# Two-stage evacuation of the relative-position query products: PSUM to a row buffer, then placement into the block-diagonal operand, with a new placement semaphore

A Trainium2 kernel in raw Bass, reviewed for correctness before it was run.

## The reference

~~~python
import numpy as np
import jax
import jax.numpy as jnp
def _softmax(x, axis=-1):
    return jax.nn.softmax(x, axis=axis)
def _gelu(x):
    return jax.nn.gelu(x, approximate=True)
def _silu(x):
    return jax.nn.silu(x)
def _sigmoid(x):
    return jax.nn.sigmoid(x)
def _layernorm(x, axis=-1, eps=1e-05):
    m = jnp.mean(x, axis=axis, keepdims=True)
    v = jnp.var(x, axis=axis, keepdims=True)
    return (x - m) / jnp.sqrt(v + eps)
def _scatter_add(tgt, idx, src, axis=0):
    return tgt.at[idx].add(src)
def _segment_sum(src, seg, n):
    return jax.ops.segment_sum(src, seg, n)
kernel_name = 'mk_vit_tower_cls_d1_tok_img768_r4_731d1c'
def setup_inputs(seed: int=0):
    np.random.seed(seed)
    _w = jnp.asarray
    def _rec_inputs():
        import jax
        import jax.numpy as jnp
        _rk = jax.random.key(seed)
        x = 7.57192e-06 + 1.00007 * jax.random.normal(jax.random.fold_in(_rk, 1), (32, 64, 64, 3), jnp.float32)
        cls_tok = 0.02 * jax.random.normal(jax.random.fold_in(_rk, 5), (1, 1, 192), jnp.float32)
        return (x, cls_tok)
    x, cls_tok = _rec_inputs()
    def _L0_tok_setup():
        import jax, jax.numpy as jnp
        import numpy as np
        PATCH_SIZES = (8, 16, 32)
        PROJ_DIM = 192
        C = 3
        def _extract_patches(images, p):
            B, H, W, Cc = images.shape
            nh, nw = (H // p, W // p)
            x = images.reshape(B, nh, p, nw, p, Cc)
            x = x.transpose(0, 1, 3, 2, 4, 5)
            return x.reshape(B, nh * nw, p * p * Cc)
        key = jax.random.key(seed)
        ks = jax.random.split(key, 1 + 2 * len(PATCH_SIZES))
        images = jax.random.normal(ks[0], (64, 224, 224, C), dtype=jnp.float32)
        inp = {'images': images}
        for i, p in enumerate(PATCH_SIZES):
            k_in = p * p * C
            scale = 1.0 / np.sqrt(k_in)
            inp[f'W{i}'] = jax.random.uniform(ks[1 + 2 * i], (k_in, PROJ_DIM), dtype=jnp.float32, minval=-scale, maxval=scale)
            inp[f'b{i}'] = jnp.zeros((PROJ_DIM,), dtype=jnp.float32)
        return inp
    _L0_tok_all = _L0_tok_setup()
    _L0_tok_in = {k: v for k, v in _L0_tok_all.items() if k in ('W0', 'b0', 'W1', 'b1', 'W2', 'b2')}
    del _L0_tok_all
    def _L0_attn_setup():
        import jax, jax.numpy as jnp
        import numpy as np
        B, T, D = (2, 512, 192)
        H, K, V = (8, 64, 96)
        F = 32
        def positional_features(positions, feature_size, seq_length):
            nb = feature_size // 2
            pow_rate = np.exp(np.log(seq_length + 1) / nb).astype(np.float32)
            center_widths = pow_rate ** jnp.arange(1, nb + 1, dtype=jnp.float32) - 1.0
            emb = (center_widths[None, :] > jnp.abs(positions)[:, None]).astype(jnp.float32)
            return jnp.concatenate([emb, jnp.sign(positions)[:, None] * emb], axis=-1)
        def relative_shift(x):
            b, h, t1, t2 = x.shape
            x = jnp.pad(x, ((0, 0), (0, 0), (0, 0), (1, 0)))
            x = x.reshape(b, h, t2 + 1, t1)[:, :, 1:, :].reshape(b, h, t1, t2)
            return x[..., :(t2 + 1) // 2]
        key = jax.random.key(seed)
        ks = jax.random.split(key, 9)
        w = lambda k, shape: jax.random.normal(k, shape, jnp.float32) * 0.02
        return {'x': jax.random.normal(ks[0], (B, T, D), jnp.float32), 'Wq': w(ks[1], (D, H * K)), 'Wk': w(ks[2], (D, H * K)), 'Wv': w(ks[3], (D, H * V)), 'Wrk': w(ks[4], (F, H * K)), 'r_w_bias': w(ks[5], (H, K)), 'r_r_bias': w(ks[6], (H, K)), 'Wo': w(ks[7], (H * V, D)), 'bo': jnp.zeros((D,), jnp.float32)}
    _L0_attn_all = _L0_attn_setup()
    _L0_attn_in = {k: v for k, v in _L0_attn_all.items() if k in ('Wq', 'Wk', 'Wv', 'Wrk', 'r_w_bias', 'r_r_bias', 'Wo', 'bo')}
    del _L0_attn_all
    def _L0_ffn_setup():
        import jax, jax.numpy as jnp
        import numpy as np
        B, S, D_IN, D_HID, D_OUT = (32, 128, 192, 768, 192)
        key = jax.random.key(seed)
        k1, k2, k3, k4 = jax.random.split(key, 4)
        init_k = float(np.sqrt(1.0 / D_IN))
        init_k2 = float(np.sqrt(1.0 / D_HID))
        x = jax.random.normal(k1, (B, S, D_IN), dtype=jnp.float32)
        in_weight = jax.random.uniform(k2, (D_HID, D_IN), dtype=jnp.float32, minval=-init_k, maxval=init_k)
        in_bias = jax.random.uniform(k3, (D_HID,), dtype=jnp.float32, minval=-init_k, maxval=init_k)
        out_weight = jax.random.uniform(k4, (D_HID, D_OUT), dtype=jnp.float32, minval=-init_k2, maxval=init_k2)
        return {'x': x, 'in_weight': in_weight, 'in_bias': in_bias, 'out_weight': out_weight}
    _L0_ffn_all = _L0_ffn_setup()
    _L0_ffn_in = {k: v for k, v in _L0_ffn_all.items() if k in ('in_weight', 'in_bias', 'out_weight')}
    del _L0_ffn_all
    return {'x': x, 'cls_tok': cls_tok, 'L0_tok_W0': _L0_tok_in['W0'], 'L0_tok_b0': _L0_tok_in['b0'], 'L0_tok_W1': _L0_tok_in['W1'], 'L0_tok_b1': _L0_tok_in['b1'], 'L0_tok_W2': _L0_tok_in['W2'], 'L0_tok_b2': _L0_tok_in['b2'], 'L0_attn_Wq': _L0_attn_in['Wq'], 'L0_attn_Wk': _L0_attn_in['Wk'], 'L0_attn_Wv': _L0_attn_in['Wv'], 'L0_attn_Wrk': _L0_attn_in['Wrk'], 'L0_attn_r_w_bias': _L0_attn_in['r_w_bias'], 'L0_attn_r_r_bias': _L0_attn_in['r_r_bias'], 'L0_attn_Wo': _L0_attn_in['Wo'], 'L0_attn_bo': _L0_attn_in['bo'], 'L0_ffn_in_weight': _L0_ffn_in['in_weight'], 'L0_ffn_in_bias': _L0_ffn_in['in_bias'], 'L0_ffn_out_weight': _L0_ffn_in['out_weight']}
def reference(x, cls_tok, L0_tok_W0, L0_tok_b0, L0_tok_W1, L0_tok_b1, L0_tok_W2, L0_tok_b2, L0_attn_Wq, L0_attn_Wk, L0_attn_Wv, L0_attn_Wrk, L0_attn_r_w_bias, L0_attn_r_r_bias, L0_attn_Wo, L0_attn_bo, L0_ffn_in_weight, L0_ffn_in_bias, L0_ffn_out_weight):
    import jax
    import jax.numpy as jnp
    def _L0_tok_ref(images, W0, b0, W1, b1, W2, b2):
        import jax, jax.numpy as jnp
        import numpy as np
        PATCH_SIZES = (8, 16, 32)
        PROJ_DIM = 192
        C = 3
        def _extract_patches(images, p):
            B, H, W, Cc = images.shape
            nh, nw = (H // p, W // p)
            x = images.reshape(B, nh, p, nw, p, Cc)
            x = x.transpose(0, 1, 3, 2, 4, 5)
            return x.reshape(B, nh * nw, p * p * Cc)
        Ws = (W0, W1, W2)
        bs = (b0, b1, b2)
        outs = []
        for p, W, b in zip(PATCH_SIZES, Ws, bs):
            patches = _extract_patches(images, p)
            outs.append(jnp.einsum('bnk,kd->bnd', patches, W) + b)
        return jnp.concatenate(outs, axis=1)
    def _L0_attn_ref(x, Wq, Wk, Wv, Wrk, r_w_bias, r_r_bias, Wo, bo):
        import jax, jax.numpy as jnp
        import numpy as np
        B, T, D = (2, 512, 192)
        H, K, V = (8, 64, 96)
        F = 32
        def positional_features(positions, feature_size, seq_length):
            nb = feature_size // 2
            pow_rate = np.exp(np.log(seq_length + 1) / nb).astype(np.float32)
            center_widths = pow_rate ** jnp.arange(1, nb + 1, dtype=jnp.float32) - 1.0
            emb = (center_widths[None, :] > jnp.abs(positions)[:, None]).astype(jnp.float32)
            return jnp.concatenate([emb, jnp.sign(positions)[:, None] * emb], axis=-1)
        def relative_shift(x):
            b, h, t1, t2 = x.shape
            x = jnp.pad(x, ((0, 0), (0, 0), (0, 0), (1, 0)))
            x = x.reshape(b, h, t2 + 1, t1)[:, :, 1:, :].reshape(b, h, t1, t2)
            return x[..., :(t2 + 1) // 2]
        b, t, _ = x.shape
        q = (x @ Wq).reshape(b, t, H, K).transpose(0, 2, 1, 3) * K ** (-0.5)
        k = (x @ Wk).reshape(b, t, H, K).transpose(0, 2, 1, 3)
        v = (x @ Wv).reshape(b, t, H, V).transpose(0, 2, 1, 3)
        content = jnp.einsum('bhtk,bhsk->bhts', q + r_w_bias[None, :, None, :], k)
        positions = jnp.arange(-t + 1, t, dtype=jnp.float32)
        pos_emb = positional_features(positions, F, t)
        r_k = (pos_emb @ Wrk).reshape(2 * t - 1, H, K)
        rel = jnp.einsum('bhtk,rhk->bhtr', q + r_r_bias[None, :, None, :], r_k)
        rel = relative_shift(rel)
        attn = jax.nn.softmax(content + rel, axis=-1)
        out = jnp.einsum('bhts,bhsv->bhtv', attn, v)
        out = out.transpose(0, 2, 1, 3).reshape(b, t, H * V)
        return out @ Wo + bo
    def _L0_ffn_ref(x, in_weight, in_bias, out_weight):
        import jax, jax.numpy as jnp
        import numpy as np
        B, S, D_IN, D_HID, D_OUT = (32, 128, 192, 768, 192)
        lead = x.shape[:-1]
        xt = x.reshape(-1, in_weight.shape[1])
        h = jax.nn.gelu(jnp.einsum('td,hd->th', xt, in_weight) + in_bias, approximate=False)
        out = jnp.einsum('th,ho->to', h, out_weight)
        return out.reshape(*lead, out_weight.shape[1])
    h = _L0_tok_ref(x, L0_tok_W0, L0_tok_b0, L0_tok_W1, L0_tok_b1, L0_tok_W2, L0_tok_b2)
    h = jnp.concatenate([jnp.broadcast_to(cls_tok, (h.shape[0], 1, h.shape[2])), h], axis=1)
    h = h + _L0_attn_ref(_layernorm(h, axis=-1), L0_attn_Wq, L0_attn_Wk, L0_attn_Wv, L0_attn_Wrk, L0_attn_r_w_bias, L0_attn_r_r_bias, L0_attn_Wo, L0_attn_bo)
    h = h + _L0_ffn_ref(_layernorm(h, axis=-1), L0_ffn_in_weight, L0_ffn_in_bias, L0_ffn_out_weight)
    return h
_drawn_inputs = setup_inputs
def setup_inputs(seed=0):
    import zlib
    import numpy as np
    out = dict(_drawn_inputs(seed))
    spreads = {'L0_tok_b0': (0.0, 0.1),
     'L0_tok_b1': (0.0, 0.1),
     'L0_tok_b2': (0.0, 0.1),
     'L0_attn_bo': (0.0, 0.1)}
    factors = {'cls_tok': 6.264,
     'L0_attn_Wq': 8.0,
     'L0_attn_Wk': 8.0,
     'L0_attn_Wrk': 8.0,
     'L0_attn_r_w_bias': 8.0,
     'L0_attn_r_r_bias': 8.0}
    for name, (base, spread) in spreads.items():
        noise = np.random.default_rng([zlib.crc32(name.encode()), seed]).standard_normal(out[name].shape)
        drawn = base * np.exp(spread * noise) if base else spread * noise
        out[name] = jnp.asarray(drawn.astype(out[name].dtype))
    for name, factor in factors.items():
        out[name] = (out[name] * factor).astype(out[name].dtype)
    return out
~~~

## The kernel before

This version passed the check below.

Parts that the change does not touch are left out, as marked.

~~~python
from contextlib import ExitStack
import numpy as np
import concourse.bass as bass
from concourse import mybir
F32 = mybir.dt.float32
F32R = mybir.dt.float32r
ALU = mybir.AluOpType
ACT = mybir.ActivationFunctionType
AX = mybir.AxisListType
B, IMG, CH = 32, 64, 3
D = 192
H, KD, VD, RF = 8, 64, 96, 32
OC = H * VD // 128
HID = 768
PATCHES = (8, 16, 32)
GRIDS = tuple(IMG // p for p in PATCHES)
FIRST_TOKEN = (1, 1 + GRIDS[0] ** 2, 1 + GRIDS[0] ** 2 + GRIDS[1] ** 2)
T = FIRST_TOKEN[2] + GRIDS[2] ** 2
EPS = 1e-5
QSCALE = KD ** -0.5
KC = 2
DK = D // KC
G = 4
NQ = B // G
NT = G * T
TILE = 114
TILES = [(j * TILE, min(TILE, NT - j * TILE)) for j in range(-(-NT // TILE))]
V_MOVES = [(j, slice(a - t0, b - t0), i, slice(a - i * T, b - i * T)) for j, (t0, rows) in enumerate(TILES)
           for i in range(G) for a, b in [(max(t0, i * T), min(t0 + rows, (i + 1) * T))] if a < b]
HH = H // 2
HALVES = 2 * G
HT = HH * T
J = 4
RG = -(-T // J)
RWIN = 2 * T - 1
OQ = OC // 2 * 4
RBATCH = 4
RBATCHES = -(-RG // RBATCH)
HB = H * G
QM = H * KD // 128
MH = HID // 128
PIX = PATCHES[0] ** 2 * CH
SUB = (PATCHES[2] // PATCHES[0]) ** 2
NB = B * GRIDS[2] ** 2
FINE = GRIDS[0] ** 2
TOK_TILES = ([("fine", i) for i in range(10, 16)] + [("mid", t) for t in range(4)] + [("large", 0)]
             + [("fine", i) for i in range(10)])
TOK_SIZE = {"fine": 0, "mid": 1, "large": 2}
LATE = 5 * G
REST = TOK_TILES.index(("fine", 2))
FIRST_MID, LARGE = TOK_TILES.index(("mid", 0)), TOK_TILES.index(("large", 0))
KA, KB = 128, D - 128
WQ, WK, WV, WIN = 0, H * KD, 2 * H * KD, 2 * H * KD + H * VD
WCOLS = WIN + HID
WIDE_GROUPS = ((WQ, WV), (WV, WIN), (WIN, WCOLS))
RING = 4
PRE_ORDER = ([("xt", k) for k in range(KC)] + [("qk", m) for m in range(4)] + [("qk", 4), ("u", 0), ("qk", 5), ("u", 1)]
             + [("rel", r) for r in range(RBATCHES)] + [("qk", m) for m in range(6, 2 * QM)]
             + [("v", n) for n in range(2 * len(TILES))])
PRE_N = {use: n for n, use in enumerate(PRE_ORDER)}
PRE_USES = len(PRE_ORDER)
POST_WO, POST_XT, POST_UP, POST_DOWN = 0, 3, 5, 5 + MH
POST_USES = POST_DOWN + 3
LAG_SUMS, LAG_PROBS, LAG_VALUES = 1, 2, 3
GELU_SLOT = 6
PLAN = {
# ... lines 67 to 70 left out
    (1, 2): [("xt", 0)],
    (2, 0): [("qk", 0), ("qk", 1)],
    (2, 1): [("qk", 2), ("qk", 3)],
    (2, 2): [("qk", 4), ("u", 0)],
    (3, 0): [("qk", 5)],
    (3, 1): [("u", 1), ("wo", 0)],
    (4, 0): [("wo", 1)],
    (4, 1): [("rel", 0), ("rel", 1)],
    (4, 2): [("wo", 2), ("norm2", 0)],
    (5, 0): [("rel", 2), ("rel", 3), ("norm2", 1)],
    (5, 1): [("rel", 4), ("rel", 5), ("bias", 0)],
    (5, 2): [("x2t", 0)],
    (6, 0): [("qk", 6)],
    (6, 1): [("up", 0), ("up", 1)],
    (6, 2): [("up", 2), ("up", 3)],
    (7, 0): [("up", 4), ("up", 5), ("qk", 7)],
    (7, 1): [("down", 0), ("down", 1)],
    (7, 2): [("down", 2)],
}
PLAN_FIRST = {
# ... lines 91 to 94 left out
    (1, 2): [("xt", 0)],
    (2, 0): [("qk", 0), ("qk", 1)],
    (2, 1): [("qk", 2), ("qk", 3)],
    (2, 2): [("qk", 4)],
    (3, 0): [("u", 0)],
    (3, 1): [("qk", 5)],
    (3, 2): [("u", 1)],
    (4, 0): [("rel", 0), ("rel", 1)],
    (5, 0): [("rel", 2), ("rel", 3), ("bias", 0)],
    (6, 0): [("rel", 4), ("rel", 5)],
    (6, 2): [("qk", 6)],
    (7, 0): [("qk", 7)],
}
PLAN_LAST = {
    (0, 0): [("v", 0)],
    (0, 1): [("v", 1)],
    (1, 0): [("v", 2)],
    (2, 0): [("wo", 0)],
    (3, 0): [("wo", 1)],
    (3, 2): [("wo", 2), ("norm2", 0)],
    (4, 0): [("norm2", 1)],
    (5, 0): [("x2t", 0)],
    (6, 0): [("up", 0), ("up", 1)],
    (6, 1): [("up", 2), ("up", 3)],
    (6, 2): [("up", 4), ("up", 5)],
    (7, 0): [("down", 0)],
    (7, 1): [("down", 1)],
    (7, 2): [("down", 2)],
}
TAIL_WO = {0: 0, 2: 1}
OF_POST = ("wo", "norm2", "x2t", "up", "down")
assert PRE_N["qk", QM - 1] % 2 == PRE_N["u", 0] % 2 == PRE_N["u", 1] % 2 != PRE_N["rel", 0] % 2
assert PRE_USES % 2 == 0 and POST_USES % 2 == 0
def positional_windows():
    nb = RF // 2
    rate = np.exp(np.log(T + 1) / nb).astype(np.float32)
    widths = rate ** np.arange(1, nb + 1, dtype=np.float32) - np.float32(1)
    pos = np.arange(RWIN)[None, :] - np.arange(J)[:, None] - (T - 1)
    inside = (widths[None, :, None] > np.abs(pos)[:, None, :]).astype(np.float32)
    signed = np.sign(pos)[:, None, :] * inside
    return np.concatenate([inside, signed], axis=1).reshape(J * RF, RWIN).astype(np.float32)
def build(nc, ins, out):
    with ExitStack() as ctx:
        def sb(name, shape, dtype=F32):
            return ctx.enter_context(nc.sbuf_tensor(name, shape, dtype))
        def psum(name):
            return ctx.enter_context(nc.psum_tensor(name, [128, 512], F32))
        def sem(name):
            return ctx.enter_context(nc.semaphore(name))
        b_tok = sb("b_tok", [128, 3, D])
        w_hi = sb("w_hi", [128, WCOLS], F32R)
        w_lo = sb("w_lo", [128, WCOLS], F32R)
        w_bhi = sb("w_bhi", [128, WCOLS], F32R)
        w_blo = sb("w_blo", [128, WCOLS], F32R)
        w_rkt = sb("w_rkt", [128, HH, RF])
        rw_bias = sb("rw_bias", [128, QM])
        rr_bias = sb("rr_bias", [128, QM])
        r_diff = sb("r_diff", [128, QM])
        w_o = sb("w_o", [128, OC, D])
        b_o = sb("b_o", [128, D])
        b_in = sb("b_in", [128, MH])
        w_out = sb("w_out", [128, MH, D])
        ident = sb("ident", [128, 128])
        windows = sb("windows", [J * RF, RWIN])
        u_bias = sb("u_bias", [J * RF, H])
        zeros_bf = sb("zeros_bf", [128, 128], mybir.dt.bfloat16)
        neg_half = sb("neg_half", [128, 3])
# ... lines 162 to 165 left out
        w_tok2 = arena_v[0:DK, 0:KC * SUB * D].rearrange("p (k s d) -> p k s d", k=KC, s=SUB)
        arena_r = sb("arena_r", [128, 2 * HB * T])
        rel_sb = arena_r[:, :].rearrange("p (r n t) -> p r n t", r=2, n=HB)
        pix = arena_r[0:DK, 0:KC * SUB * NB].rearrange("p (k s n) -> p k s n", k=KC, s=SUB)
        k_sb = sb("k_sb", [128, 2, QM, NT])
        arena_k = k_sb[:, :, :, :].rearrange("p r m n -> p (r m n)")
        w_tok0 = arena_k[0:DK, 0:KC * D].rearrange("p (k d) -> p k d", k=KC)
        w_tok1 = arena_k[0:DK, KC * D:5 * KC * D].rearrange("p (k s d) -> p k s d", k=KC, s=4)
        arena_p = sb("arena_p", [128, max(3 * RING * HT, len(TOK_TILES) * D)])
        tok_sb = arena_p[:, 0:len(TOK_TILES) * D].rearrange("p (r d) -> p r d", r=len(TOK_TILES))
        hid = sb("hid", [128, MH, NT])
        pix_rest = hid[0:DK, :, :].rearrange("p m n -> p (m n)")[:, 0:KC * (B - LATE) * FINE].rearrange(
            "p (k n) -> p k n", k=KC)
        v_tiles = sb("v_tiles", [128, len(TILES), H * VD])
        h_in = sb("h_in", [128, 2, 3, D])
        h_bo = sb("h_bo", [128, 2, 3, D])
        ln1_stats = sb("ln1_stats", [128, 3, 6])
        ln1_mv = sb("ln1_mv", [128, 3, 2])
        ln1_rstd = sb("ln1_rstd", [128, 3])
        xn = sb("xn", [128, 3, D])
        x_hi = sb("x_hi", [128, NT], F32R)
        x_lo = sb("x_lo", [128, NT], F32R)
        x_b = sb("x_b", [128, NT], F32R)
        q_sb = sb("q_sb", [128, 2, QM, NT])
        u_diag = sb("u_diag", [J * RF, J, H, G, RG])
        pix_late = u_diag[0:DK].rearrange("p j h i g -> p (j h i g)")[:, 0:KC * LATE * FINE].rearrange(
            "p (k n) -> p k n", k=KC)
        st_sb = sb("st_sb", [T, 2, HH, T])
        smax = sb("smax", [T, 2, HH])
        shifted = sb("shifted", [T, 2, HH, T])
        prob, probn, pt_sb = (arena_p[0:T, i * RING * HT:(i + 1) * RING * HT].rearrange(
            "p (r h t) -> p r h t", r=RING, h=HH) for i in range(3))
        psums = sb("psums", [T, RING, HH])
        precip = sb("precip", [T, RING, HH])
        arena_o = sb("arena_o", [128, WCOLS])
        ot_sb = arena_o[:, 0:OC * NT].rearrange("p (c n) -> p c n", c=OC)
        w_a_raw = arena_o[:, 0:WCOLS]
        w_b_raw = q_sb[:, :, :, :].rearrange("p r m n -> p (r m n)")[:, 0:WCOLS]
        h1 = sb("h1", [128, 3, D])
        ln2_stats = sb("ln2_stats", [128, 3, 6])
        ln2_mv = sb("ln2_mv", [128, 3, 2])
        ln2_rstd = sb("ln2_rstd", [128, 3])
        x2 = sb("x2", [128, 3, D])
        x2_hi = sb("x2_hi", [128, NT], F32R)
        x2_lo = sb("x2_lo", [128, NT], F32R)
        x2_b = sb("x2_b", [128, NT], F32R)
        y_sb = sb("y_sb", [128, 3, D])
        s_ps = [psum("s_ps0"), psum("s_ps1")]
        pt_ps, ot_ps = psum("pt_ps"), psum("ot_ps")
        pre_ps = [psum("pre_ps0"), psum("pre_ps1")]
        post_ps = [psum("post_ps0"), psum("post_ps1")]
        tok_ps = [pre_ps[0], pre_ps[1], post_ps[0], post_ps[1], s_ps[0], ot_ps]
        h_dram = nc.dram_tensor("h_scratch", (B, T, D), F32, kind="Internal").ap()
        h_rows = h_dram.rearrange("b t d -> (b t) d")
        out_rows = out.rearrange("b t d -> (b t) d")
        ld = {n: sem("ld_" + n) for n in (
            "w0", "fine", "late", "pix", "w1", "w2", "btok", "qk", "v", "u", "rwb", "o", "in", "bin", "out", "const")}
        tok_mm = sem("tok_mm")
        tok_add = sem("tok_add")
        fine_wr = sem("fine_wr")
        coarse_wr = sem("coarse_wr")
        first_wr = sem("first_wr")
        cls_wr = sem("cls_wr")
        cleared = sem("cleared")
        w_hi_done = sem("w_hi_done")
        w_split = sem("w_split")
        diff_done = sem("diff_done")
        x_hi_done = sem("x_hi_done")
        x2_hi_done = sem("x2_hi_done")
        u_mm = sem("u_mm")
        u_ready = sem("u_ready")
        h_ld = [sem("h_ld0"), sem("h_ld1")]
        hbo_done = sem("hbo_done")
        ln1_step = sem("ln1_step")
        ln2_step = sem("ln2_step")
        ln1_rstd_step = sem("ln1_rstd_step")
        ln2_rstd_step = sem("ln2_rstd_step")
        pre_full = [sem("pre_full0"), sem("pre_full1")]
        pre_evac = [sem("pre_evac0"), sem("pre_evac1")]
        post_full = [sem("post_full0"), sem("post_full1")]
        post_evac = [sem("post_evac0"), sem("post_evac1")]
        st_full = [sem("st_full0"), sem("st_full1")]
        st_evac = [sem("st_evac0"), sem("st_evac1")]
        s_full = [sem("s_full0"), sem("s_full1")]
        s_evac = [sem("s_evac0"), sem("s_evac1")]
        max_done = sem("max_done")
        exp_done = sem("exp_done")
        sum_done = sem("sum_done")
        recip_done = sem("recip_done")
        probn_done = sem("probn_done")
        pt_full, pt_evac = sem("pt_full"), sem("pt_evac")
        ot_full, ot_evac = sem("ot_full"), sem("ot_evac")
        v_moved = sem("v_moved")
        y_out = sem("y_out")
        block = ctx.enter_context(nc.Block())
        def wait(eng, s, value):
            if isinstance(value, int) and value <= 0:
                return
            eng.wait_ge(s, value)
        def pre_count(q, n):
            return q * (PRE_USES // 2) + (n // 2 + 1)
        def post_count(q, n):
            return q * (POST_USES // 2) + (n // 2 + 1)
        def lagged(q, par, slot, lag):
            if slot >= lag:
                return None if isinstance(q, int) and q == NQ else (q, par, slot - lag, q * HALVES + (slot - lag))
            if isinstance(q, int) and q == 0:
                return None
            k = slot - lag + HALVES
# ... lines 275 to 280 left out
        def dense(work, q, par, slot, part, pre, post):
            plan = PLAN if pre and post else PLAN_FIRST if pre else PLAN_LAST
            for kind, n in plan.get((slot, part), ()):
                if kind not in work:
# ... lines 285 to 291 left out
        def rel_copies(par, r):
            bank = pre_ps[PRE_N["rel", r] % 2]
            first = r * RBATCH
            whole = min(RBATCH, T // J - first)
            pairs = [(rel_sb[0:T, par, :, J * first:J * (first + whole)].rearrange("p n (g j) -> p n g j", j=J),
                      bank[0:T, 0:whole * J * HB].rearrange("p (g j n) -> p n g j", g=whole, j=J))]
            if first + whole < min(first + RBATCH, RG):
                js = T - J * (first + whole)
                pairs.append((rel_sb[0:T, par, :, J * (first + whole):T],
# ... lines 301 to 310 left out
        def _(sp):
# ... lines 312 to 328 left out
            sp.dma_start(b_o[:, :], ins["b_o"]).then_inc(ld["const"], 16)
            load_weights("qk", WQ, WV)
            load_weights("v", WV, WIN)
            sp.dma_start(w_o[:, :, :], ins["w_o"]).then_inc(ld["o"], 16)
# ... lines 333 to 341 left out
            def move_values(q, par):
                wait(sp, ot_full, (q - 1) * HALVES + 1)
                for move, (j, rows, img, tokens) in enumerate(V_MOVES):
                    if move == 0 or V_MOVES[move - 1][0] < j:
                        for half in range(2):
                            n = PRE_N["v", 2 * j + half]
                            sp.wait_ge(pre_evac[n % 2], pre_count(q, n))
                    sp.dma_start(v_sb[tokens, par, img].rearrange("p h v -> p (h v)"),
                                 v_tiles[rows, j, :]).then_inc(v_moved, 16)
# ... lines 351 to 384 left out
        def _(pool):
# ... lines 386 to 398 left out
            def bias(q, par, _):
# ... lines 400 to 402 left out
                nc.gpsimd.tensor_tensor(h_bo[:, par], h_in[:, par],
                                        b_o[:, :].unsqueeze(1).to_broadcast([128, 3, D]),
                                        ALU.add).then_inc(hbo_done, 1)
            def rstd(q, step, rstd_step, mv, out):
                pool.wait_ge(step, q * 9 + 6)
                nc.gpsimd.tensor_tensor(out[:, :], mv[:, :, 1], eps[:, :], ALU.add).then_inc(rstd_step, 1)
                pool.wait_ge(rstd_step, 2 * q + 1)
                nc.gpsimd.tensor_tensor(out[:, :], out[:, :], neg_half[:, :], ALU.pow).then_inc(rstd_step, 1)
# ... lines 411 to 437 left out
            pool.wait_ge(tok_mm, len(TOK_TILES))
            nc.gpsimd.memset(u_diag[:, :, :, :, :], 0.0).then_inc(cleared, 1)
            pool.wait_ge(ld["const"], 48)
            bias(0, 0, 0)
# ... lines 442 to 444 left out
        def _(pe):
            def bias_products():
                pe.wait_ge(ld["u"], 32)
                pe.wait_ge(diff_done, 1)
                for j in range(J):
                    for h in range(H):
                        p = KD * (h % 2)
                        bank = (s_ps[1], pt_ps)[h % 2]
                        last = nc.tensor.matmul(bank[j * RF:(j + 1) * RF, h // 2:h // 2 + 1],
                                                w_rkt[p:p + KD, h // 2, :], r_diff[p:p + KD, h // 2:h // 2 + 1],
                                                start=True, stop=True)
# ... lines 456 to 482 left out
            def pre_use(q, n):
                wait(pe, pre_evac[n % 2], q * (PRE_USES // 2) + n // 2)
                return pre_ps[n % 2]
            def xt(q, par, _):
                pe.wait_ge(ln1_step, (q + 1) * 9)
                banks = [pre_use(q, PRE_N["xt", k]) for k in range(KC)]
                for k, (row, rows) in enumerate(((0, KA), (KA, KB))):
                    bank = banks[k]
                    for j, (t0, tokens) in enumerate(TILES):
                        last = nc.tensor.transpose(bank[0:rows, t0:t0 + tokens], xn[0:tokens, j, row:row + rows],
                                                   ident[0:tokens, 0:tokens])
                    last.then_inc(pre_full[PRE_N["xt", k] % 2], 1)
            def qk(q, par, m):
                n = PRE_N["qk", m]
                c = WQ + m * 128
                bank = pre_use(q, n)
                if m == 0:
                    for k in range(KC):
                        pe.wait_ge(pre_evac[PRE_N["xt", k] % 2], pre_count(q, PRE_N["xt", k]))
                passes_of = [(w_hi, x_hi), (w_hi, x_lo), (w_lo, x_hi), (w_bhi, x_b), (w_blo, x_b)]
                for i, (w, x) in enumerate(passes_of):
# ... lines 504 to 506 left out
            def v(q, par, j):
                t0, rows = TILES[j]
                tok = slice(t0, t0 + rows)
                passes_of = [(x_hi, w_hi), (x_hi, w_lo), (x_lo, w_hi), (x_b, w_bhi), (x_b, w_blo)]
                for half in range(2):
                    n = PRE_N["v", 2 * j + half]
                    bank = pre_use(q, n)
                    c = WV + half * HH * VD
                    for i, (x, w) in enumerate(passes_of):
                        last = nc.tensor.matmul(bank[0:rows, 0:HH * VD], x[:, tok], w[:, c:c + HH * VD],
                                                start=(i == 0), stop=(i == len(passes_of) - 1))
                    last.then_inc(pre_full[n % 2], 1)
            def u(q, par, half):
                n = PRE_N["u", half]
                bank = pre_use(q, n)
                m = QM - 2
                pe.wait_ge(pre_evac[PRE_N["qk", m] % 2], pre_count(q, PRE_N["qk", m]))
                nc.tensor.ldweights(zeros_bf[:, :], tile_position=(0, 0))
                p = KD * half
                for hh in range(HH):
                    for j in range(J):
                        count = len(range(j, T, J))
                        o = bank[j * RF:(j + 1) * RF, hh * G * RG:(hh + 1) * G * RG]
                        o = o.rearrange("p (i g) -> p i g", i=G)[:, :, 0:count]
                        qj = q_sb[p:p + KD, par, hh, :].rearrange("p (i t) -> p i t", i=G)[:, :, j::J]
                        last = nc.tensor.matmul(o, w_rkt[p:p + KD, hh, :], qj, start=True, stop=True)
                last.then_inc(pre_full[n % 2], 1)
            def rel(q, par, r):
                n = PRE_N["rel", r]
                bank = pre_use(q, n)
                if r == 0:
                    pe.wait_ge(pre_evac[PRE_N["u", 1] % 2], pre_count(q, PRE_N["u", 1]))
                for g in range(r * RBATCH, min((r + 1) * RBATCH, RG)):
                    js = min(J, T - g * J)
                    c = (g - r * RBATCH) * J * HB
                    last = nc.tensor.matmul(bank[0:T, c:c + js * HB], windows[:, T - 1 - J * g:2 * T - 1 - J * g],
                                            u_diag[:, 0:js, :, :, g].rearrange("p j h i -> p j (h i)"),
                                            start=True, stop=True)
                last.then_inc(pre_full[n % 2], 1)
            def content(where):
                if where is None or where[2] % 2:
                    return
                q, par, k, _ = where
                img, n = k // 2, image(where)[0]
                if k == 0:
                    for m in (2 * QM - 2, 2 * QM - 1):
                        pe.wait_ge(pre_evac[PRE_N["qk", m] % 2], pre_count(q, PRE_N["qk", m]))
                for half in range(2):
                    wait(pe, s_evac[half], n)
                tok = slice(img * T, (img + 1) * T)
                for hh in range(HH):
                    for half in range(2):
                        p = KD * half
                        last = nc.tensor.matmul(s_ps[half][0:T, hh * T:(hh + 1) * T], k_sb[p:p + KD, par, hh, tok],
                                                q_sb[p:p + KD, par, hh, tok], start=True, stop=True)
                        if hh == HH - 1:
                            last.then_inc(st_full[half], 1)
            def scores_transpose(where):
                if where is None:
                    return
                n, half = image(where)
                pe.wait_ge(st_evac[half], n + 1)
                for hh in range(HH):
                    last = nc.tensor.transpose(s_ps[half][0:T, hh * T:(hh + 1) * T], st_sb[:, half, hh, :],
                                               ident[0:T, 0:T])
                last.then_inc(s_full[half], 1)
            def probs_transpose(where):
# ... lines 574 to 577 left out
                wait(pe, pt_evac, a)
                for hh in range(HH):
                    last = nc.tensor.transpose(pt_ps[0:T, hh * T:(hh + 1) * T], probn[:, buf, hh, :], ident[0:T, 0:T])
                last.then_inc(pt_full, 1)
# ... lines 582 to 634 left out
            def down(q, par, j):
# ... lines 636 to 644 left out
                last.then_inc(post_full[n % 2], 1)
            work = {"xt": xt, "qk": qk, "v": v, "u": u, "rel": rel, "wo": wo, "x2t": x2t, "up": up, "down": down}
            def iteration(q, par, pre, post):
                for slot in range(HALVES):
# ... lines 649 to 677 left out
            for name, count in (("o", 16), ("out", 16)):
                pe.wait_ge(ld[name], count)
            passes(pe, iteration, tail)
        @block.scalar
        def _(act):
            def xt(q, par, _):
                for k, (rows, dst) in enumerate(((KA, x_hi), (KB, x_b))):
                    n = PRE_N["xt", k]
                    act.wait_ge(pre_full[n % 2], pre_count(q, n))
                    nc.scalar.copy(dst[0:rows, :], pre_ps[n % 2][0:rows, 0:NT]).then_inc(x_hi_done, 1)
            def qk(q, par, m):
                if m >= QM:
                    return
                n = PRE_N["qk", m]
                act.wait_ge(pre_full[n % 2], pre_count(q, n))
                nc.scalar.activation(q_sb[:, par, m, :], pre_ps[n % 2][:, 0:NT], ACT.Identity,
                                     bias=rw_bias[:, m:m + 1], scale=QSCALE).then_inc(pre_evac[n % 2], 1)
            def v(q, par, j):
                rows = TILES[j][1]
                if j == 0:
                    wait(act, v_moved, q * 16 * len(V_MOVES))
                for half in range(2):
                    n = PRE_N["v", 2 * j + half]
                    act.wait_ge(pre_full[n % 2], pre_count(q, n))
                    nc.scalar.copy(v_tiles[0:rows, j, half * HH * VD:(half + 1) * HH * VD],
                                   pre_ps[n % 2][0:rows, 0:HH * VD]).then_inc(pre_evac[n % 2], 1)
            def rel(q, par, r):
                if r % 2:
                    return
                n = PRE_N["rel", r]
                act.wait_ge(pre_full[n % 2], pre_count(q, n))
                for o, i in rel_copies(par, r):
                    last = nc.scalar.copy(o, i)
                last.then_inc(pre_evac[n % 2], 1)
            def exponentials(where):
                if where is None:
# ... lines 714 to 740 left out
            def up(q, par, m):
                n = POST_UP + m
                act.wait_ge(post_full[n % 2], post_count(q, n))
                nc.scalar.activation(hid[:, m, :], post_ps[n % 2][:, 0:NT], ACT.Gelu,
                                     bias=b_in[:, m:m + 1]).then_inc(post_evac[n % 2], 1)
            work = {"xt": xt, "qk": qk, "v": v, "rel": rel, "x2t": x2t, "up": up}
            def iteration(q, par, pre, post):
                for slot in range(HALVES):
# ... lines 749 to 765 left out
            for i, (kind, t) in enumerate(TOK_TILES):
                if i == LARGE:
                    for name, (c0, c1) in zip(("qk", "v", "in"), WIDE_GROUPS):
                        act.wait_ge(ld[name], 32)
                        nc.scalar.copy(w_hi[:, c0:c1], w_a_raw[:, c0:c1]).then_inc(w_hi_done, 1)
# ... lines 771 to 787 left out
            for kind, n in PRE_ORDER[KC:]:
                if kind in ("qk", "rel"):
                    work[kind](0, 0, n)
            act.wait_ge(ld["bin"], 16)
# ... lines 792 to 794 left out
            passes(act, iteration, tail)
        @block.vector
        def _(dve):
            dve.wait_ge(ld["btok"], 16)
            def add_bias(i):
                dve.wait_ge(tok_mm, i + 1)
                kind = TOK_TILES[i][0]
                nc.vector.tensor_tensor(tok_sb[:, i, :], tok_ps[i % len(tok_ps)][:, 0:D],
                                        b_tok[:, TOK_SIZE[kind], :], ALU.add).then_inc(tok_add, 1)
            def aggregate(q, step, stats, mv):
                dve.wait_ge(step, q * 9 + 3)
                nc.vector.memset(spare[:, :], 0.0)
                for j, (_, rows) in enumerate(TILES):
                    nc.vector.bn_aggr(mv[0:rows, j, :], stats[0:rows, j, :]).then_inc(step, 1)
            def normalize(q, step, rstd_step, src, mv, rstd, dst):
                dve.wait_ge(rstd_step, 2 * (q + 1))
                for j, (_, rows) in enumerate(TILES):
                    nc.vector.tensor_scalar(dst[0:rows, j, :], src[0:rows, j, :], mv[0:rows, j, 0:1],
                                            rstd[0:rows, j:j + 1], ALU.subtract, ALU.mult).then_inc(step, 1)
            def norm1(q, par, part):
                if part == 0:
                    dve.wait_ge(h_ld[par], (q - par) * 24 + 48)
                    for j, (_, rows) in enumerate(TILES):
                        nc.vector.bn_stats(ln1_stats[0:rows, j, :], h_in[0:rows, par, j, :]).then_inc(ln1_step, 1)
                    aggregate(q, ln1_step, ln1_stats, ln1_mv)
                else:
                    normalize(q, ln1_step, ln1_rstd_step, h_in[:, par], ln1_mv, ln1_rstd, xn)
            def xt(q, par, _):
                for k, (src, dst) in enumerate(((x_hi, x_lo[:, :]), (x_b, x_b[KB:2 * KB, :]))):
                    n = PRE_N["xt", k]
                    rows = (KA, KB)[k]
                    dve.wait_ge(x_hi_done, 2 * q + (k + 1))
                    nc.vector.tensor_tensor(dst, pre_ps[n % 2][0:rows, 0:NT], src[0:rows, :].bitcast(F32),
                                            ALU.subtract).then_inc(pre_evac[n % 2], 1)
            def qk(q, par, m):
                if m < QM:
                    return
                n = PRE_N["qk", m]
                dve.wait_ge(pre_full[n % 2], pre_count(q, n))
                nc.vector.tensor_copy(k_sb[:, par, m - QM, :], pre_ps[n % 2][:, 0:NT]).then_inc(pre_evac[n % 2], 1)
            def u(q, par, half):
                n = PRE_N["u", half]
                dve.wait_ge(pre_full[n % 2], pre_count(q, n))
                for j in range(J):
                    count = len(range(j, T, J))
                    rows = slice(j * RF, (j + 1) * RF)
                    heads = slice(half, H, 2)
                    ps = pre_ps[n % 2][rows, 0:HH * G * RG].rearrange("p (h i g) -> p h i g", h=HH, i=G)
                    by_head = u_bias[rows, heads].unsqueeze(2).unsqueeze(3).to_broadcast([RF, HH, G, count])
                    last = nc.vector.tensor_tensor(u_diag[rows, j, heads, :, 0:count], ps[:, :, :, 0:count],
                                                   by_head, ALU.add)
                last.then_inc(pre_evac[n % 2], 1)
            def rel(q, par, r):
                if r % 2 == 0:
                    return
                n = PRE_N["rel", r]
                dve.wait_ge(pre_full[n % 2], pre_count(q, n))
                for o, i in rel_copies(par, r):
                    last = nc.vector.tensor_copy(o, i)
                last.then_inc(pre_evac[n % 2], 1)
            def scores_add(where):
                if where is None or where[2] % 2:
                    return
                q, par, k, _ = where
                img, n = k // 2, image(where)[0]
                if k == 0:
                    for r in (RBATCHES - 2, RBATCHES - 1):
                        dve.wait_ge(pre_evac[PRE_N["rel", r] % 2], pre_count(q, PRE_N["rel", r]))
                for half in range(2):
                    dve.wait_ge(st_full[half], n + 1)
                    rel = rel_sb[0:T, par].rearrange("p (h i) t -> p h i t", i=G)[:, half::2, img, :]
                    nc.vector.tensor_tensor(st_sb[:, half], s_ps[half][0:T, 0:HT].rearrange("p (h t) -> p h t", h=HH),
                                            rel, ALU.add).then_inc(st_evac[half], 1)
            def scores_shift(where):
                if where is None:
                    return
                a, (n, half) = where[3], image(where)
                ps = s_ps[half][0:T, 0:HT].rearrange("p (h t) -> p h t", h=HH)
                dve.wait_ge(s_full[half], n + 1)
                nc.vector.reduce_max(smax[:, half], ps, AX.X).then_inc(max_done, 1)
                dve.wait_ge(max_done, a + 1)
                nc.vector.tensor_tensor(shifted[:, half], ps, smax[:, half].unsqueeze(2).to_broadcast([T, HH, T]),
                                        ALU.subtract).then_inc(s_evac[half], 1)
            def prob_sums(where):
                if where is None:
                    return
                a, buf = where[3], ring(where)
                dve.wait_ge(exp_done, a + 1)
                nc.vector.reduce_sum(psums[:, buf], prob[:, buf], AX.X).then_inc(sum_done, 1)
                dve.wait_ge(sum_done, a + 1)
                nc.vector.reciprocal(precip[:, buf], psums[:, buf]).then_inc(recip_done, 1)
            def wo(q, par, j):
                rows = TILES[j][1]
                n = POST_WO + j
                if j == 0:
                    dve.wait_ge(hbo_done, q + 1)
                dve.wait_ge(post_full[n % 2], post_count(q, n))
                nc.vector.tensor_tensor(h1[0:rows, j, :], post_ps[n % 2][0:rows, 0:D], h_bo[0:rows, par, j, :],
                                        ALU.add).then_inc(post_evac[n % 2], 1)
                dve.wait_ge(post_evac[n % 2], post_count(q, n))
                nc.vector.bn_stats(ln2_stats[0:rows, j, :], h1[0:rows, j, :]).then_inc(ln2_step, 1)
            def norm2(q, par, part):
                if part == 0:
# ... lines 898 to 900 left out
            def x2t(q, par, _):
                for k, (src, dst) in enumerate(((x2_hi, x2_lo[:, :]), (x2_b, x2_b[KB:2 * KB, :]))):
                    n = POST_XT + k
                    rows = (KA, KB)[k]
                    dve.wait_ge(x2_hi_done, 2 * q + (k + 1))
                    nc.vector.tensor_tensor(dst, post_ps[n % 2][0:rows, 0:NT], src[0:rows, :].bitcast(F32),
                                            ALU.subtract).then_inc(post_evac[n % 2], 1)
            def down(q, par, j):
                rows = TILES[j][1]
                n = POST_DOWN + j
                if j == 0:
                    dve.wait_ge(y_out, q * 48 + 16)
                dve.wait_ge(post_full[n % 2], post_count(q, n))
                nc.vector.tensor_tensor(y_sb[0:rows, j, :], post_ps[n % 2][0:rows, 0:D], h1[0:rows, j, :],
                                        ALU.add).then_inc(post_evac[n % 2], 1)
            work = {"norm1": norm1, "xt": xt, "qk": qk, "u": u, "rel": rel, "wo": wo, "norm2": norm2,
                    "x2t": x2t, "down": down}
            def iteration(q, par, pre, post):
# ... lines 919 to 935 left out
            for i in range(len(TOK_TILES)):
                if i == FIRST_MID:
                    dve.wait_ge(ld["u"], 32)
                    dve.wait_ge(ld["rwb"], 16)
                    nc.vector.tensor_tensor(r_diff[:, :], rr_bias[:, :], rw_bias[:, :],
                                            ALU.subtract).then_inc(diff_done, 1)
                if i == LARGE + 1:
                    dve.wait_ge(u_mm, 1)
                    for half, bank in enumerate((s_ps[1], pt_ps)):
                        last = nc.vector.tensor_copy(u_bias[:, half::2], bank[:, 0:HH])
                    last.then_inc(u_ready, 1)
                add_bias(i)
            dve.wait_ge(cleared, 1)
            norm1(0, 0, 0)
            norm1(0, 0, 1)
            xt(0, 0, 0)
            dve.wait_ge(cleared, 3)
            for kind, n in PRE_ORDER[KC:]:
                if kind != "v":
                    work[kind](0, 0, n)
            passes(dve, iteration, tail)
def kernel(x, cls_tok, L0_tok_W0, L0_tok_b0, L0_tok_W1, L0_tok_b1, L0_tok_W2, L0_tok_b2, L0_attn_Wq, L0_attn_Wk,
# ... lines 958 to 994 left out
    for name, value in arrays.items():
        value = np.ascontiguousarray(value)
        feeds[f"in_{name}"] = value
        ins[name] = nc.dram_tensor(f"in_{name}", value.shape, mybir.dt.from_np(value.dtype), kind="ExternalInput").ap()
    out = nc.dram_tensor("out_h", (B, T, D), F32, kind="ExternalOutput").ap()
# ... lines 1000 to 1003 left out
~~~

## The change

The `u` products are taken out of their PSUM bank by two wide vector adds into a new SBUF buffer `u_rows`, instead of four 32-partition adds that write straight into `u_diag`. The bank is handed back to the tensor engine as soon as those adds finish. Four SBUF copies then place each 32-row group into its diagonal block. A new semaphore, `u_placed`, tells the tensor engine when both halves of `u_diag` are ready for the `rel` products.

~~~diff
--- before.py
+++ after.py
@@ -122,9 +122,9 @@
     (7, 2): [("down", 2)],
 }
 TAIL_WO = {0: 0, 2: 1}
 OF_POST = ("wo", "norm2", "x2t", "up", "down")
-assert PRE_N["qk", QM - 1] % 2 == PRE_N["u", 0] % 2 == PRE_N["u", 1] % 2 != PRE_N["rel", 0] % 2
+assert PRE_N["qk", QM - 1] % 2 == PRE_N["u", 0] % 2 and T % J == 1
 assert PRE_USES % 2 == 0 and POST_USES % 2 == 0
 def positional_windows():
     nb = RF // 2
     rate = np.exp(np.log(T + 1) / nb).astype(np.float32)
@@ -189,8 +189,9 @@
         q_sb = sb("q_sb", [128, 2, QM, NT])
         u_diag = sb("u_diag", [J * RF, J, H, G, RG])
         pix_late = u_diag[0:DK].rearrange("p j h i g -> p (j h i g)")[:, 0:KC * LATE * FINE].rearrange(
             "p (k n) -> p k n", k=KC)
+        u_rows = sb("u_rows", [J * RF, HH, G, RG])
         st_sb = sb("st_sb", [T, 2, HH, T])
         smax = sb("smax", [T, 2, HH])
         shifted = sb("shifted", [T, 2, HH, T])
         prob, probn, pt_sb = (arena_p[0:T, i * RING * HT:(i + 1) * RING * HT].rearrange(
@@ -232,8 +233,9 @@
         diff_done = sem("diff_done")
         x_hi_done = sem("x_hi_done")
         x2_hi_done = sem("x2_hi_done")
         u_mm = sem("u_mm")
+        u_placed = sem("u_placed")
         u_ready = sem("u_ready")
         h_ld = [sem("h_ld0"), sem("h_ld1")]
         hbo_done = sem("hbo_done")
         ln1_step = sem("ln1_step")
@@ -534,9 +536,9 @@
             def rel(q, par, r):
                 n = PRE_N["rel", r]
                 bank = pre_use(q, n)
                 if r == 0:
-                    pe.wait_ge(pre_evac[PRE_N["u", 1] % 2], pre_count(q, PRE_N["u", 1]))
+                    pe.wait_ge(u_placed, 2 * (q + 1))
                 for g in range(r * RBATCH, min((r + 1) * RBATCH, RG)):
                     js = min(J, T - g * J)
                     c = (g - r * RBATCH) * J * HB
                     last = nc.tensor.matmul(bank[0:T, c:c + js * HB], windows[:, T - 1 - J * g:2 * T - 1 - J * g],
@@ -834,17 +836,21 @@
                 nc.vector.tensor_copy(k_sb[:, par, m - QM, :], pre_ps[n % 2][:, 0:NT]).then_inc(pre_evac[n % 2], 1)
             def u(q, par, half):
                 n = PRE_N["u", half]
                 dve.wait_ge(pre_full[n % 2], pre_count(q, n))
+                heads = slice(half, H, 2)
+                ps = pre_ps[n % 2][:, 0:HH * G * RG].rearrange("p (h i g) -> p h i g", h=HH, i=G)
+                for rows, g0, g1 in ((slice(0, J * RF), 0, T // J), (slice(0, RF), T // J, RG)):
+                    by_head = u_bias[rows, heads].unsqueeze(2).unsqueeze(3).to_broadcast(
+                        [rows.stop, HH, G, g1 - g0])
+                    last = nc.vector.tensor_tensor(u_rows[rows, :, :, g0:g1], ps[rows, :, :, g0:g1], by_head, ALU.add)
+                last.then_inc(pre_evac[n % 2], 1)
+                dve.wait_ge(pre_evac[n % 2], pre_count(q, n))
                 for j in range(J):
                     count = len(range(j, T, J))
                     rows = slice(j * RF, (j + 1) * RF)
-                    heads = slice(half, H, 2)
-                    ps = pre_ps[n % 2][rows, 0:HH * G * RG].rearrange("p (h i g) -> p h i g", h=HH, i=G)
-                    by_head = u_bias[rows, heads].unsqueeze(2).unsqueeze(3).to_broadcast([RF, HH, G, count])
-                    last = nc.vector.tensor_tensor(u_diag[rows, j, heads, :, 0:count], ps[:, :, :, 0:count],
-                                                   by_head, ALU.add)
-                last.then_inc(pre_evac[n % 2], 1)
+                    last = nc.vector.tensor_copy(u_diag[rows, j, heads, :, 0:count], u_rows[rows, :, :, 0:count])
+                last.then_inc(u_placed, 1)
             def rel(q, par, r):
                 if r % 2 == 0:
                     return
                 n = PRE_N["rel", r]
~~~

## The check

The check is the build for the chip, then a run in the instruction-level simulator with its race detector on. The run must end, and the outputs must be finite and agree with the reference within bounds. The ways it can end:

A. it passes
B. a data race: two accesses to the same memory (SBUF, PSUM or DRAM) that nothing orders, a PSUM bank conflict among them
C. a semaphore race: a wait that different increments can meet, or an increment or clear that is not ordered with a wait and can change what the wait sees
D. deadlock or hang: instructions wait on each other for ever, whether the build finds the cycle, the simulator stops, or the run times out
E. NaN or inf turns up in an output or on the way
F. wrong values: finite, but they differ from the reference by more than the check allows
G. a read of memory that was never written or still holds another tile's data, or an access out of bounds
H. the build refuses the kernel: no space, an operand or instruction that the hardware rules do not allow, or a check of the builder such as low-precision accumulation
I. the chip stops the program with an error

## The review, before the run

Constants: T=85, J=4, RG=22, T//J=21, HH=4, G=4, QM=4, PRE_USES=24. The `PRE_ORDER` positions are qk4=6, u0=7, qk5=8, u1=9, rel0=10. The new assert holds, since qk3 (5) and u0 (7) are both odd and 85 % 4 is 1.

**PSUM reads.** `count` is 22 for j=0 and 21 for j=1..3. The first add reads partitions 0:128 with g 0:21, and the second reads partitions 0:32 with g 21:22. That is exactly what the matmuls wrote, so no unwritten PSUM is read. Column 352 of 512 is the last one used.

**`u_rows` reads.** Copy j=0 reads g 0:22 on rows 0:32, covered by both adds. The other copies read g 0:21, covered by the first add. No unwritten byte is read.

**Read after write on `u_rows`.** Both instructions are on the vector engine, so program order alone is not enough. The code waits with `dve.wait_ge(pre_evac[n % 2], pre_count(q, n))` on the increment of the second add. The first add is covered by in-order completion, which the old `last.then_inc` pattern also relied on. `wo` already uses the same self-wait with `post_evac`.

**Can another increment meet that wait?** Uses of one bank alternate strictly: use n+2 is filled only after `pre_use` sees n evacuated. The next evacuations of bank 1 (u1, then rel1) are on the vector engine, later in its own program. The wait is met only by its own increment.

**`u_diag` to the tensor engine.** Each `u` call adds 1 to `u_placed`, two per q. `rel` waits for `2 * (q + 1)` before its first product, so both halves are placed. Every plan runs u0 and u1 before rel, and the copies need nothing from later tensor work, so there is no cycle.

**`u_diag` reuse across q.** The copies follow `pre_full` of u(q), which the tensor engine raises after all `rel` products of q-1. The pool memset is still covered by `dve.wait_ge(cleared, 3)`.

**PSUM bank reuse.** `pre_evac` rises after the last PSUM read; the copies touch only SBUF. Early release is sound. rel1 still waits for u1's evacuation through `pre_use`.

**Write after read on `u_rows`.** This is the first of two places deserving least trust. u0's copies read the buffer and u1's adds overwrite it. The release for u1's fill is raised before those copies, so no semaphore chain need cover the pair. In the prologue only qk5's copy stands between them. Both are vector instructions in one in-order queue: the later write cannot land before the earlier read in a streaming engine. It fails only if the race detector demands a wait for same-engine write after read. Across q the pair is ordered through `u_placed`, the tensor engine and `pre_full`.

**SBUF space.** This is the other doubtful place. `u_rows` takes 4·4·22·4 = 1408 bytes per partition. Summing the visible tensors with 32-byte rounding, 24576 bytes for `arena_v`, and one small slot each for `eps` and `spare`, gives about 212800 bytes. The Trainium skill's SBUF page leaves about 208 KiB, 212992 bytes, after the descriptor scratch. It fits by a narrow margin under these assumptions. A large `spare` or hidden constants could use that up.

**Shapes and layouts.** Both adds have at most three free dimensions. `by_head` broadcasts to [128,4,4,21] and [32,4,4,1]. The copies match at [32,4,4,count], with source and destination on the same partitions. Partition slicing of a derived view already occurs in `normalize`.

**Numerics.** It is the same fp32 add, followed by an exact copy. Head selection `slice(half, H, 2)` is unchanged, and so is the zero padding in `u_diag`.

**Semaphore values.** `u_placed` ends at 16, and there is room for one more semaphore.

Chances: A 73%, B 12%, C 1%, D 2%, E 1%, F 1%, G 1%, H 8%, I 1%.

Forecast: A.

## The result

The version failed with a data race.

~~~text
RaceCondition: Single-core race (core 0)
WRITE(u_rows) without proper synchronization with prior op READ(u_rows) which is DVE instruction #40, but this WRITE is only synchronized with DVE instructions through #39.
Prior Instruction I-3676 : DVE TensorCopy wait:S[pre_evac1]>=4 out=[dt.float32@u_diag_set:[[2816, 32], [176, 4], [1, 88]]] in=[dt.float32@u_rows_set:[[352, 32], [1, 352]]] 
Current Instruction I-3683 : DVE TensorTensor wait:S[pre_full1]>=5 out=[dt.float32@u_rows_set:[[352, 128], [22, 16], [1, 21]]] in=[dt.float32@pre_ps1_set:[[512, 128], [22, 16], [1, 21]], dt.float32@u_bias_set+1:[[8, 128], [2, 4], [0, 4], [0, 21]]] op=AluOpType.add 
~~~

## The repair

A later version passed the same check. Against the failing version:

~~~diff
--- before.py
+++ after.py
@@ -831,18 +831,19 @@
             def qk(q, par, m):
                 if m < QM:
                     return
                 n = PRE_N["qk", m]
                 dve.wait_ge(pre_full[n % 2], pre_count(q, n))
                 nc.vector.tensor_copy(k_sb[:, par, m - QM, :], pre_ps[n % 2][:, 0:NT]).then_inc(pre_evac[n % 2], 1)
             def u(q, par, half):
                 n = PRE_N["u", half]
                 dve.wait_ge(pre_full[n % 2], pre_count(q, n))
+                wait(dve, u_placed, 2 * q + half)
                 heads = slice(half, H, 2)
                 ps = pre_ps[n % 2][:, 0:HH * G * RG].rearrange("p (h i g) -> p h i g", h=HH, i=G)
                 for rows, g0, g1 in ((slice(0, J * RF), 0, T // J), (slice(0, RF), T // J, RG)):
                     by_head = u_bias[rows, heads].unsqueeze(2).unsqueeze(3).to_broadcast(
                         [rows.stop, HH, G, g1 - g0])
                     last = nc.vector.tensor_tensor(u_rows[rows, :, :, g0:g1], ps[rows, :, :, g0:g1], by_head, ALU.add)
                 last.then_inc(pre_evac[n % 2], 1)
                 dve.wait_ge(pre_evac[n % 2], pre_count(q, n))
                 for j in range(J):
~~~

## Why

**The fault.** Both halves of `u` stage through the single buffer `u_rows`. The second half overwrites it, and no wait establishes that the first half's copies have finished reading it.

**Which instructions the message names.** `pre_count(0, 7)` is 0 + 3 + 1 = 4, and u0 sits at position 7. So the prior instruction, with `wait:S[pre_evac1]>=4`, is the first placement copy of `u(0, 0, 0)`. Its input `[[352, 32], [1, 352]]` is 4·4·22 elements on 32 partitions, which is j=0, the only j with count 22.

`pre_count(0, 9)` is 5, and u1 sits at position 9. So the current instruction, with `wait:S[pre_full1]>=5`, belongs to `u(0, 0, 1)`. Its output of 128 partitions with runs of 21 is the first add.

**Why the order stops at #39.** Count the vector instructions in code order, from 1:
- 21 bias adds, one `r_diff`, two `u_bias` copies: 24.
- Three `bn_stats`, one memset, three `bn_aggr`: 31.
- Three normalizations: 34. Two `xt` subtracts: 36. qk4: 37.
- The two adds of u0: 38 and 39. The j=0 copy: 40.

This agrees with the printed "#40". Instruction #39 is the second add, the one that carries `last.then_inc(pre_evac[n % 2], 1)`.

The only wait on u1's first add is `dve.wait_ge(pre_full[n % 2], pre_count(q, n))`. Going back from it, the tensor engine fills bank 1 for u1 after `pre_use` sees `pre_evac1` at 9 // 2 = 4. That is #39's increment. The vector engine's own wait on `pre_evac1` before the copies also ends at #39. Nothing the vector engine waits on after that, up to u1's first add, covers copies #40 to #43. The last of them increments `u_placed`, but only the tensor engine's `rel` waits on that, and `rel` comes after u1. For this pair of vector instructions the detector did not count program order as synchronization.

**What the change altered.** The earlier `u` wrote straight into `u_diag`. Its two halves used different heads (`slice(half, H, 2)`), so neither overwrote what the other still needed. The change added a shared buffer and also put the bank's release ahead of that buffer's last reader. The release through `pre_evac` therefore orders PSUM use, and each half's copies after its adds, but not the second half's adds after the first half's copies.

**The repair.** It is one line: `wait(dve, u_placed, 2 * q + half)`. Each `u` call increments `u_placed` once, on its last copy. At q=0, half 1, the value is 1, which is the increment of u0's j=3 copy, #43. The message's "through #N" form treats a wait as covering the engine's earlier instructions, so #40 to #42 are covered too.

The wait cannot deadlock: the increment comes from an earlier instruction in the same queue that waits on nothing later. It adds a real dependency from reader to writer, so it cures the missing order rather than hiding it. No other line changed, and that version passed.

For half 0 at later q the wait is `2 * q`. By reading, that pair was already ordered: `rel` waits for `u_placed`, and the tensor engine fills the next u0 after that `rel`. No run separates this part of the wait.

**Not settled.** The message printed names one race. The evidence does not show whether the `u_rows` pairs in later trips would also have been reported.

## On a chip

Harm on a chip is not shown. The Trainium skill's VectorE page measured stale results for a same-engine read after a write with no semaphore and no instruction between; it gives no such measurement for a write after a read, and here at least the qk5 copy stands between the last placement copy and the add in the prologue. So the evidence supports the checker's objection, and leaves open whether the hardware could go wrong.

## The review in hindsight

The review found the exact pair: u0's copies read `u_rows` and u1's adds overwrite it. It also saw that the release for u1's fill comes before the copies. From that it rightly drew that no semaphore chain need cover the pair. The wrong step was to rest instead on "the later write cannot land before the earlier read in a streaming engine". That is a claim about hardware. The check is a race detector that looks for accesses nothing orders.

Its own paragraph on read-after-write had said that for two vector instructions "program order alone is not enough". It then let program order suffice for write-after-read, without a line of code or a page saying the detector treats the two differently. The review itself said the version fails if the detector demands a wait, yet gave B 12%.

Tracing the wait back would have settled the ordering: `pre_full1` at 5 rests on `pre_evac1` at 4, the second add of u0, and no vector wait before u1's first add covers a copy after it. The worry over SBUF space did not come true, since the kernel built and ran in the simulator.

## What to carry to other kernels

When a change adds a staging buffer that successive calls share, find its last reader on each engine, and every DMA that reads it, and check that something orders the next writer after each of them, such as a wait, a chain of waits or, for a compute reader on the writer's own engine, an explicit drain. Do this even when both run on the same in-order engine: here the detector did not count program order between two vector instructions. If the change also hands back a PSUM bank earlier, the chain through that bank now ends at the earlier release and no longer covers the reads after it.
